# A change to a kernel

A Trainium2 kernel in Tile. Each change is traced through the code before it is run; then its result is given, and at the end why.

## The inputs

The reference program's inputs, by name, type and shape:

~~~text
L0_attn_x: float32 [4, 1024, 256]
L0_attn_w_qkv: float32 [768, 256]
L0_attn_w_proj: float32 [256, 256]
L0_attn_b_proj: float32 [256]
L0_attn_q_gamma: float32 [16]
L0_attn_q_beta: float32 [16]
L0_attn_k_gamma: float32 [16]
L0_attn_k_beta: float32 [16]
L0_ffn_w_gate: int32 [768, 256]
L0_ffn_w_up: int32 [768, 256]
L0_ffn_w_down: int32 [256, 768]
L1_attn_w_qkv: float32 [256, 768]
L1_attn_w_out: float32 [256, 256]
L1_attn_head_scales: float32 [8]
L1_ffn_norm_weight: float32 [256]
L1_ffn_router_weight: float32 [16, 256]
L1_ffn_router_bias: float32 [16]
L1_ffn_fc1_weight: float32 [12, 1024, 256]
L1_ffn_fc1_bias: float32 [12, 1024]
L1_ffn_fc2_weight: float32 [12, 256, 1024]
L1_ffn_fc2_bias: float32 [12, 256]
L1_ffn_constant_vectors: float32 [2, 256]
~~~

## The kernel

This version passes the check below. Parts that the changes do not touch are left out, as marked.

~~~python
from contextlib import ExitStack
import numpy as np
import concourse.bass as bass
import concourse.tile as tile
from concourse import mybir
from concourse._compat import with_exitstack
from concourse.masks import make_identity
F32 = mybir.dt.float32
BF16 = mybir.dt.bfloat16
I32 = mybir.dt.int32
AF = mybir.ActivationFunctionType
ALU = mybir.AluOpType
AX = mybir.AxisListType
PSUM = bass.MemoryType.PSUM
DRAM = bass.MemoryType.DRAM
P = 128
B, S, C = 4, 1024, 256
N = B * S
NT = N // P
TB = S // P
# ... lines 21 to 23 left out
FF1, E, EM, CAP = 1024, 16, 12, 512
ECH = CAP // P
NSLOT = EM * CAP
ROW = C + 4
NEG = -1.0e30
@with_exitstack
def postln_layers_kernel(ctx: ExitStack, tc: tile.TileContext, a: dict, out: bass.AP):
    nc = tc.nc
    const = ctx.enter_context(tc.tile_pool(name="const", bufs=1))
    dram = ctx.enter_context(tc.tile_pool(name="dram", bufs=1, space=DRAM))
    ident = const.tile([P, P], F32, name="ident")
    make_identity(nc, ident)
    mask_w = const.tile([P, 512], BF16, name="mask_w")
    nc.gpsimd.memset(mask_w, 0.0)
    nc.gpsimd.affine_select(
        out=mask_w[:, 384:512],
        in_=mask_w[:, 384:512],
        pattern=[[-1, P]],
        compare_op=ALU.is_ge,
        fill=NEG,
        base=0,
        channel_multiplier=1,
    )
    masked = const.tile([P, 512], BF16, name="masked")
    neg_half = const.tile([P, 1], F32, name="neg_half")
    nc.gpsimd.memset(neg_half, -0.5)
    ident_h = const.tile([P, P], BF16, name="ident_h")
    nc.vector.tensor_copy(ident_h, ident)
    ones_h = const.tile([P, P], BF16, name="ones_h")
# ... lines 53 to 59 stand in the diff
        out=before, in_=before, pattern=[[1, P]], compare_op=ALU.is_gt, fill=0.0, base=0, channel_multiplier=-1
    )
    ones = const.tile([P, P], F32, name="ones")
    nc.gpsimd.memset(ones, 1.0)
    eidx_i = const.tile([P, E], I32, name="eidx_i")
    nc.gpsimd.iota(eidx_i, pattern=[[1, E]], base=-E, channel_multiplier=0)
# ... lines 66 to 72 stand in the diff
    count = const.tile([P, E], F32, name="count")
    nc.gpsimd.memset(count, 0.0)
    spacer = const.tile([P, 1], F32, name="spacer")
    spacer2 = const.tile([P, 1], F32, name="spacer2")
    def transpose_to(dst, src, pool, name, copy):
        n = dst.shape[1]
        pt = pool.tile([P, 512], F32, tag="m", name=name)
        for i in range(n):
            nc.tensor.transpose(pt[:, i * P : (i + 1) * P], src(i), ident)
        copy(dst, pt[:, : n * P].rearrange("p (n q) -> p n q", n=n))
    def inv_std(work, var, n, name, rs=None):
        if rs is None:
            rs = work.tile([P, n], F32, tag="rstd", bufs=4, name=f"rs_{name}")
        nc.gpsimd.tensor_scalar(rs, var, 1e-5, None, ALU.add)
        nc.gpsimd.tensor_tensor(rs, rs, neg_half.to_broadcast([P, n]), ALU.pow)
        return rs
    def normalise(x, mean, rs):
        nc.vector.tensor_scalar(x, x, mean, rs, ALU.subtract, ALU.mult)
    with ExitStack() as main:
# ... lines 92 to 98 left out
        ordered = ExitStack()
        ordered.enter_context(tc.manual_schedule())
        due = []
        now_at = [0]
        def later(n, fn):
            due.append((now_at[0] + n, fn))
# ... lines 105 to 121 left out
        def load_ahead():
            b, j, name = xin_next.pop(0)
            t = fa.tile([P, 2, 256], F32, tag="xin", bufs=2, name=f"xin{name}_{b}_{j}")
            lo = b * S + j * 256
            nc.sync.dma_start(t, a["xT"][:, lo : lo + 256].rearrange("(c p) n -> p c n", p=P))
            xin_here.append(((b, j, name), t))
        def take_xin(b, j, name):
            key, t = xin_here.pop(0)
# ... lines 130 to 133 left out
        w0 = fa.tile([P, 2, 3 * C], F32, name="w0")
# ... lines 135 to 150 left out
        nc.scalar.dma_start(gam.rearrange("p s d -> p (s d)"), a["gamma"].partition_broadcast(P))
        bet = act.tile([P, 2, D0], F32, tag="avs", bufs=2, name="bet")
        nc.scalar.dma_start(bet.rearrange("p s d -> p (s d)"), a["beta"].partition_broadcast(P))
        nc.scalar.activation(spacer, neg_half, AF.Sqrt, scale=-1.0)
        wsum0 = act.tile([P, 2, 16], F32, tag="hT", bufs=1, name="wsum0")
        def centre(pr):
            w4 = w0[:, :, pr * 256 : (pr + 1) * 256].rearrange("p c (h d) -> p c h d", h=16)
            nc.vector.tensor_reduce(wsum0, w4, AX.X, ALU.add)
            nc.vector.tensor_scalar_mul(wsum0, wsum0, -1.0 / D0)
            nc.vector.tensor_tensor(w4, w4, wsum0.unsqueeze(3).to_broadcast([P, 2, 16, D0]), ALU.add)
# ... lines 161 to 165 left out
        for s in range(2):
            k = float(D0) ** -0.5 if s == 0 else 1.0
            c_, s_, b_ = [fa.tile([P, TB, D0], F32, name=f"rope_{n}_{s}") for n in ("gc", "gs", "bt")]
            x_ = fa.tile([P, TB, D0], F32, tag="tmpz", bufs=1, name=f"rope_x_{s}")
            for dst, vec, m in ((c_, gam, k * D0**0.5), (b_, bet, k)):
                nc.vector.tensor_tensor(dst, cosT, vec[:, s : s + 1, :].to_broadcast([P, TB, D0]), ALU.mult)
                nc.vector.tensor_scalar_mul(dst, dst, m)
            for dst, vec, m in ((s_, gam, k * D0**0.5), (x_, bet, k)):
                for to, of in swaps:
                    nc.vector.tensor_tensor(
                        dst[:, :, to], sinT[:, :, to], vec[:, s : s + 1, of].to_broadcast([P, TB, half]), ALU.mult
                    )
                nc.vector.tensor_scalar_mul(dst, dst, m)
            nc.vector.tensor_tensor(b_, b_, x_, ALU.add)
            gc.append(c_)
            gs.append(s_)
            bt.append(b_)
        tokq = []
        for i in range(2):
            tok = fa.tile([P, TB, 4, 32], F32, name=f"tokq_{i}")
            nc.gpsimd.memset(tok, 0.0)
            tokq.append(tok)
# ... lines 188 to 195 left out
        def project_qk(pr):
# ... lines 197 to 201 left out
            def roots(lo, hi):
                r = flat[:, lo:hi]
# ... lines 204 to 206 left out
            def piece(j, big):
# ... lines 208 to 219 left out
                nc.scalar.copy(xr[:, 2 * j : 2 * j + 2].rearrange("p t s h d -> p (t s h d)"), ps)
                def sums():
                    nc.vector.tensor_reduce(
                        flat[:, j * 32 : (j + 1) * 32], sq.rearrange("p (h d) -> p h d", d=D0), AX.X, ALU.add
# ... lines 224 to 233 left out
        def project_v(b):
            def piece(j, big):
# ... lines 236 to 248 left out
                nc.scalar.copy(va0[:, 2 * j : 2 * j + 2, :, 0:D0], ps.rearrange("p (t h d) -> p t h d", t=2, h=H0))
            return [lambda big, j=j: piece(j, big) for j in range(4)]
        qk_d, ss_d, v_d = {}, {}, {}
        for b in range(1, B):
            v_d[b] = dram.tile([P, TB * C], F32, name=f"v_d{b}")
# ... lines 254 to 261 left out
        def stash_qk(b, pr):
            kept = {}
            def piece(j, i, big):
# ... lines 265 to 272 left out
                nc.scalar.copy(x[:, i * 256 : (i + 1) * 256], ps[:, 0:256])
                if i == 0:
                    return
                def squares():
                    sq = act.tile([P, 512], F32, tag="q1", bufs=G1, name=f"sqs_{b}_{pr}_{j}")
                    nc.gpsimd.tensor_tensor(sq, x, x, ALU.mult)
                    ss = kept["ss"][:, j * 32 : (j + 1) * 32]
                    later(1, lambda: nc.vector.tensor_reduce(ss, sq.rearrange("p (h d) -> p h d", d=D0), AX.X, ALU.add))
# ... lines 281 to 287 left out
        def stash_v(b):
            kept = {}
            def piece(j, i, big):
# ... lines 291 to 296 left out
                nc.scalar.copy(x[:, i * 256 : (i + 1) * 256], ps[:, 0:256])
# ... lines 298 to 300 left out
        def load_heads(b, pr):
# ... lines 302 to 307 left out
            def roots(k):
                if k == 0:
                    nc.gpsimd.tensor_scalar(flat, flat, D0 * 1e-6, None, ALU.add)
# ... lines 311 to 314 left out
        def load_v(b):
            def piece(j):
                x = fa.tile([P, 2, 256], F32, tag="xin", bufs=2, name=f"vl_{b}_{j}")
                nc.sync.dma_start(x.rearrange("p c n -> p (c n)"), v_d[b][:, j * 512 : (j + 1) * 512])
                to = va0[:, 2 * j : 2 * j + 2, :, 0:D0]
                later(2, lambda: nc.scalar.copy(to, x.rearrange("p t (h d) -> p t h d", h=H0)))
            return [lambda j=j: piece(j) for j in range(4)]
        class Maxima:
            def __init__(self, b, g, engines=None):
# ... lines 324 to 329 left out
                def rotate(s, u):
                    eng, to_tok = engines[s, u], (self.tok, tokk)[s]
                    ts = slice(4 * u, 4 * u + 4)
                    x = xr[:, ts, s, hs, :]
                    if eng is nc.gpsimd:
# ... lines 335 to 337 left out
                    pool, tag = (fa, "tmpz") if eng is nc.gpsimd else (act, "sg")
                    z = pool.tile([P, 4, 4, D0], F32, tag=tag, bufs=1, name=f"z0_{b}_{g}_{s}_{u}")
                    if (s, u) == (0, 0):
                        eng.memset(self.tok[:, :, :, 16:17], 0.0)
                    for to, of in swaps:
                        eng.tensor_tensor(z[:, :, :, to], x[:, :, :, of], over_heads(gs[s][:, :, to], ts), ALU.mult)
                        yield
                    eng.tensor_tensor(y, x, over_heads(gc[s], ts), ALU.mult)
                    yield
                    eng.tensor_tensor(y, y, z, ALU.add)
                    yield
                    eng.tensor_tensor(y, y, ss[:, ts, s, hs].unsqueeze(3).to_broadcast([P, 4, 4, D0]), ALU.mult)
                    yield
                    eng.tensor_tensor(to_tok[:, ts, :, 0:D0], y, over_heads(bt[s], ts), ALU.add)
# ... lines 352 to 364 left out
            def turn(self, s, u, big=False, name=""):
# ... lines 366 to 371 left out
                nc.scalar.copy((self.kT if s else self.qT)[:, u * 512 : (u + 1) * 512], pt)
# ... lines 373 to 382 left out
            def close(self, u):
                ts = slice(4 * u, 4 * u + 4)
                nc.vector.tensor_tensor(
                    self.tok[:, ts, :, 16], self.part[:, ts, 0, :], self.part[:, ts, 1, :], ALU.min
                )
        class Attend:
# ... lines 389 to 404 left out
            def values(self, i):
# ... lines 406 to 416 left out
                if kt == TB - 1:
                    self.avs[qb] = act.tile([P, 512], F32, tag="avs", bufs=2, name=f"avs0_{self.b}_{self.g}_{qb}")
                    nc.scalar.copy(self.avs[qb], self.av)
            def unload(self, qb, big=False):
# ... lines 421 to 426 left out
                nc.vector.tensor_tensor(
# ... lines 428 to 432 left out
                    ALU.mult,
                )
        xs = {}
        def load_x(b, t):
            x = act.tile([P, C], F32, tag="x", bufs=2 * TB, name=f"x_{b}_{t}")
            nc.sync.dma_start(x, a["x"][(b * TB + t) * P : (b * TB + t + 1) * P, :])
            xs[b, t] = x
            later(4, lambda x=x: nc.gpsimd.tensor_tensor(x, x, b0p, ALU.add))
# ... lines 441 to 443 left out
        def add_residual(b, t, ps, name):
            if t % 2 == 0:
                mvs[b] = act.tile([P, 2, 2], F32, tag="mv", bufs=4, name=f"mv_{name}_{b}_{t}")
            x, mv = xs[b, t], mvs[b]
            nc.vector.tensor_tensor(x, ps, x, ALU.add)
            st = act.tile([P, 6], F32, tag="bnst", bufs=4, name=f"st_{name}_{b}_{t}")
            nc.vector.bn_stats(st, x)
            nc.vector.bn_aggr(mv[:, t % 2], st)
            if t % 2:
                key = (b, t // 2)
                def root():
                    rs = inv_std(act, mv[:, :, 1], 2, f"{name}_{b}_{t}")
                    if name == "a1":
# ... lines 457 to 459 left out
                        nc.gpsimd.tensor_tensor(rr, rs, rs, ALU.mult)
                        nc.gpsimd.tensor_tensor(rr, rr, mv[:, :, 1], ALU.mult)
                        inv_std(act, rr, 2, f"rms_{b}_{t}", rr)
                    def rows():
                        for i in range(2):
                            normalise(xs[b, t - 1 + i], mv[:, i, 0:1], rs[:, i : i + 1])
                        open_rows.discard(key)
                    later(1, rows)
                open_rows.add(key)
# ... lines 469 to 478 left out
        def out_project0(b):
            oTs = {}
            def turn(h, c, big):
                if c == 0:
                    oTs[h] = act.tile([P, 2, 512], F32, tag="hT", bufs=1, name=f"oTa0_{b}_{h}")
# ... lines 484 to 488 left out
                nc.scalar.copy(oTs[h][:, c, :], pt)
# ... lines 490 to 504 left out
        def turn_x(b, j, name, big):
# ... lines 506 to 512 left out
            nc.scalar.copy(d.rearrange("p c n -> p (c n)"), pt)
            return d
        def ffn0(b):
            xT, hT = {}, {}
            def turn(j, big):
                xT[j] = turn_x(b, j, "f", big)
            def gate_up(j, f, big):
                if f == 0:
                    hT[j] = act.tile([P, FF0 // P, 256], F32, tag="hT", bufs=1, name=f"hT_{b}_{j}")
                ps = bank(f"gu_{b}_{j}_{f}", big)
                for i, w in enumerate((wg, wu)):
# ... lines 524 to 532 left out
                nc.scalar.activation(sg, ps[:, 0:256], AF.Tanh, scale=0.5)
                nc.vector.scalar_tensor_tensor(sg, sg, 1.0, ps[:, 0:256], ALU.add, ALU.mult)
                nc.vector.tensor_tensor(hT[j][:, f, :], ps[:, 256:512], sg, ALU.mult)
            def down(j, i, big):
                dn = bank(f"dn_{b}_{j}_{i}", big)
                for f in range(FF0 // P):
                    nc.tensor.matmul(
                        dn[:, :C],
                        hT[j][:, f, i * P : (i + 1) * P],
# ... lines 542 to 545 left out
                add_residual(b, 2 * j + i, dn[:, :C], "f")
            out = [lambda big: turn(0, big)]
            for j in range(4):
                out += [lambda big, j=j, f=f: gate_up(j, f, big) for f in range(FF0 // P)]
                if j < 3:
                    out.append(lambda big, j=j: turn(j + 1, big))
# ... lines 552 to 554 left out
        def late_tile(b, shape, dt, tag, bufs, name):
            if b < B - 2:
                return act.tile(shape, dt, tag=tag, bufs=1, name=name)
            return tail.tile(shape, dt, tag=tag, bufs=bufs, name=name)
        def route(b):
# ... lines 560 to 562 left out
            def logits(j, big):
# ... lines 564 to 575 left out
                routed.add((b, j))
                for i in range(2):
                    t = 2 * j + i
                    nc.vector.scalar_tensor_tensor(
                        lgs[b][:, t, :], pl[:, i * E : (i + 1) * E], rrs[b][:, t : t + 1], rb, ALU.mult, ALU.add
                    )
            tu, lo = [[lambda big, j=j, f=f: f(j, big) for j in range(4)] for f in (turn, logits)]
            return tu, lo
        def dispatch(b, big, part=None):
            n = TB if part is None else TB // 2
            first = 0 if part is None else part * n
            name = f"{b}" if part is None else f"{b}{'ab'[part]}"
            v = {}
            def small(key, w=n, dt=F32):
                v[key] = act.tile([P, w], dt, tag=f"v_{key}", bufs=1, name=f"{key}_{name}")
                return v[key]
            def over_e(t):
                return t.unsqueeze(2).to_broadcast([P, n, E])
            def logits():
                return lgs[b][:, first : first + n, :]
            eidx_b = eidx.unsqueeze(1).to_broadcast([P, n, E])
            rows = slice(b * TB + first, b * TB + first + n)
            def choose(k):
# ... lines 599 to 605 stand in the diff
                        v[key] = act.tile([P, 2, n], F32, tag=f"v_{key}", bufs=1, name=f"{key}_{name}")
                g, i, o = v["g"][:, k], v["ei"][:, k], v["oh", k]
                nc.vector.tensor_reduce(g, lg, AX.X, ALU.max)
                nc.vector.tensor_tensor(o, lg, over_e(g), ALU.is_equal)
                nc.vector.tensor_tensor(o, o, eidx_b, ALU.mult)
                nc.vector.tensor_reduce(i, o, AX.X, ALU.min)
                nc.vector.tensor_tensor(o, eidx_b, over_e(i), ALU.is_equal)
                if k == 0:
                    nc.vector.scalar_tensor_tensor(lg, o, NEG, lg, ALU.mult, ALU.add)
                else:
                    nc.vector.tensor_tensor(v["w"][:, 1], g, v["g"][:, 0], ALU.subtract)
                    nc.vector.memset(v["w"][:, 0], 1.0)
                    nc.scalar.activation(v["w"][:, 1], v["w"][:, 1], AF.Exp)
            def queue():
                both, cum = v["both"], v["cum"]
                nc.vector.tensor_tensor(both, v["oh", 0], v["oh", 1], ALU.add)
                nc.vector.tensor_copy(cum[:, 0], count)
                for t in range(n):
                    nc.vector.tensor_tensor(cum[:, t + 1] if t + 1 < n else count, cum[:, t], both[:, t], ALU.add)
            def prepare():
                ei, none = v["ei"], none_f[:, :, rows]
                nc.vector.tensor_scalar(v["step"], ei, -float(EM), None, ALU.is_ge)
                nc.vector.tensor_scalar(v["at"], ei, float(CAP), float(NSLOT), ALU.mult, ALU.add)
                nc.vector.tensor_tensor(v["at"], v["at"], none, ALU.subtract)
                v["meta"] = meta = act.tile([P, n, 4], F32, tag="v_meta", bufs=1, name=f"meta_{name}")
                nc.vector.tensor_copy(meta[:, :, 0], ei[:, 0])
                nc.vector.tensor_copy(meta[:, :, 3].bitcast(I32), tok_i[:, rows])
            def positions():
                v["pos"] = pos = bank(f"pos_{name}", big)[:, : n * E]
                nc.tensor.matmul(pos, before, v["both"].rearrange("p t e -> p (t e)"), start=True, stop=False)
                nc.tensor.matmul(pos, ones, v["cum"].rearrange("p t e -> p (t e)"), start=False, stop=True)
            def places():
                nc.vector.tensor_copy(v["both"].rearrange("p t e -> p (t e)"), v["pos"])
            def slots():
                pk, keep, w = v["pk"], v["keep"], v["w"]
                none = none_f[:, :, rows]
                for k, scr in enumerate((logits(), v["cum"])):
                    nc.vector.tensor_tensor(scr, v["both"], v["oh", k], ALU.mult)
                    nc.vector.tensor_reduce(pk[:, k], scr, AX.X, ALU.add)
                nc.vector.tensor_scalar(keep, pk, float(CAP), None, ALU.is_lt)
                nc.vector.tensor_tensor(w, w, keep, ALU.mult)
                nc.vector.tensor_tensor(keep, keep, v["step"], ALU.mult)
                nc.vector.tensor_tensor(pk, pk, v["at"], ALU.add)
                nc.vector.tensor_tensor(pk, pk, keep, ALU.mult)
                v["si"] = si = act.tile([P, 2, n], I32, tag="v_si", bufs=2, name=f"si_{name}")
                nc.vector.tensor_tensor(si, pk, none, ALU.add)
            def weights():
                gs, gz, w, meta = small("gs"), small("gz"), v["w"], v["meta"]
                nc.vector.tensor_tensor(gs, w[:, 0], w[:, 1], ALU.add)
                nc.vector.tensor_scalar(gz, gs, 0.0, None, ALU.is_le)
                nc.vector.tensor_tensor(gs, gs, gz, ALU.add)
                nc.vector.reciprocal(gs, gs)
                nc.vector.tensor_tensor(w, w, gs.unsqueeze(1).to_broadcast([P, 2, n]), ALU.mult)
                nc.vector.tensor_tensor(meta[:, :, 1], w[:, 0], w[:, 1], ALU.subtract)
                nc.vector.tensor_copy(meta[:, :, 2], w[:, 1])
            def shares():
                v["we"] = we = act.tile([P, n, 3], F32, tag="v_we", bufs=3, name=f"we_{name}")
                wo = v["oh", 1][:, :, 1:4]
                for k, t in enumerate((we, wo)):
                    nc.vector.tensor_tensor(
                        t, v["oh", k][:, :, 1:4], v["w"][:, k].unsqueeze(2).to_broadcast([P, n, 3]), ALU.mult
                    )
                nc.vector.tensor_tensor(we, we, wo, ALU.add)
                if b < B - 2:
                    v["cv"] = fa.tile([P, 2, C], F32, tag="xin", bufs=2, name=f"cv_{name}")
                else:
                    v["cv"] = cvs
                    return
# ... lines 674 to 680 stand in the diff
                nc.vector.scalar_tensor_tensor(
                    staged(t // 2)[:, t % 2, 0:C], xs[b, u], rrs[b][:, u : u + 1], nw, ALU.mult, ALU.mult
                )
            def ends(i):
                nc.vector.tensor_copy(staged(i)[:, :, C:ROW], v["meta"][:, 2 * i : 2 * i + 2, :])
            def send(t):
                for k in range(2):
                    nc.gpsimd.memset(spacer, 0.0)
                    ins = nc.gpsimd.indirect_dma_start(
                        out=disp_d,
                        out_offset=bass.IndirectOffsetOnAxis(ap=v["si"][:, k, t : t + 1], axis=0),
                        in_=v["st", t // 2][:, t % 2, :],
                        in_offset=None,
                    )
                    for other in sent:
                        tc.declare_no_dep(ins.ins, other, reason="different rows")
                    sent.append(ins.ins)
            def base(t, k):
                x, u = xs[b, first + t], first + t
                vec = v["cv"][:, k - 1] if k else v["st", t // 2][:, t % 2, 0:C]
                nc.vector.scalar_tensor_tensor(x, vec, v["we"][:, t, k : k + 1], x, ALU.mult, ALU.add)
                if k == 2:
                    based.append(nc.sync.dma_start(acc_rows[:, b * TB + u, :], x).ins)
# ... lines 704 to 708 left out
            bases = [[lambda t=t, k=k: base(t, k) for k in range(3)] for t in range(n)]
# ... lines 710 to 712 left out
            if b < B - 2:
                out += [at_once(queue, prepare), at_once(positions, places), slots, at_once(weights, shares)]
                for t in range(n):
                    out.append(rows_[t] if t % 2 else at_once(ends_[t // 2], rows_[t]))
# ... lines 717 to 720 left out
        sent, based = [], []
        must = mybir.DependencyInfo(mybir.DependencyClass.Sync, mybir.DependencyReason.DATA)
        def load_rows(e, dm):
            n = ECH if e else 1
            for c in range(0, ECH, n):
                lo = e * CAP + c * P
                ins = nc.sync.dma_start(
                    dm[:, c : c + n], disp_d[lo : lo + n * P, :].rearrange("(c p) d -> p c d", p=P)
                )
                for other in sent:
                    tc.add_manual_dep(ins.ins, other.name, must, reason="rows of all tokens")
        qTs, kTs, va1 = {}, {}, {}
        def project1(b):
            xT = {}
            def turn(j, big):
                if j == 0:
# ... lines 737 to 739 left out
                    va1[b] = act.tile([P, TB, C], F32, tag="va1", bufs=1, name=f"va1_{b}")
                xT[j] = turn_x(b, j, "a", big)
            def piece(j, s, big):
# ... lines 743 to 750 left out
                if s == 2:
                    nc.scalar.copy(va1[b][:, 2 * j : 2 * j + 2, :].rearrange("p t c -> p (t c)"), ps)
                else:
                    for g in range(G1):
                        to = (qTs, kTs)[s][b, g][:, j * 256 : (j + 1) * 256]
                        nc.scalar.copy(to, ps[:, g * 256 : (g + 1) * 256])
            out = []
            for j in range(4):
                out.append(lambda big, j=j: turn(j, big))
# ... lines 760 to 762 left out
        class Maxima1:
# ... lines 764 to 767 left out
            def unit(self, t, u):
# ... lines 769 to 781 left out
                for h in range(4):
                    part = self.part[:, t, u, h : h + 1]
                    if diag:
                        nc.vector.tensor_tensor_reduce(
                            masked[:, :n], scs[h][:, :n], mask_w[:, 512 - n :], -1.0, -NEG, ALU.add, ALU.min, part
# ... lines 787 to 789 left out
            def split(self, u):
# ... lines 791 to 794 left out
                for k in range(3):
                    nc.vector.tensor_copy(nm3[:, :, :, k], m)
                    if k < 2:
                        nc.vector.tensor_tensor(m, m, nm3[:, :, :, k], ALU.subtract)
# ... lines 799 to 805 left out
        class Attend1:
            def __init__(self, m, oT):
                self.m, self.oT, self.b, self.g, self.pes = m, oT, m.b, m.g, {}
            def scores(self, i):
# ... lines 810 to 825 left out
                for hp in range(2):
# ... lines 827 to 829 left out
                    if kt >= 4 * qb:
                        d = pe[:, :, off : off + P]
                        nc.gpsimd.affine_select(
                            out=d,
                            in_=d,
                            pattern=[[0, 2], [1, P]],
                            compare_op=ALU.is_ge,
                            fill=0.0,
                            base=0,
                            channel_multiplier=-1,
                        )
                    pes.append(pe)
                self.pes[i] = pes
            def values(self, i):
# ... lines 844 to 850 left out
                for k, av in enumerate(self.av):
# ... lines 852 to 860 left out
                if kt == 4 * qb + 3:
# ... lines 862 to 865 left out
                    nc.scalar.copy(rc, self.av[1])
                    nc.scalar.copy(vs, self.av[0])
                    def divide(k):
                        q = slice(k * P, (k + 1) * P)
                        nc.vector.reciprocal(rc[:, q], rc[:, q])
                        to = self.oT[:, self.g, qb * 512 + k * P : qb * 512 + (k + 1) * P]
                        nc.gpsimd.tensor_tensor(to, vs[:, q], rc[:, q], ALU.mult)
# ... lines 873 to 876 left out
        def first_units(b):
            oq0[b] = act.tile([P, TB, C], F32, tag="oq", bufs=2, name=f"oq0_{b}")
            last = None
            for g in range(G0):
# ... lines 881 to 883 left out
                for i in range(16):
                    for hp in range(2):
# ... lines 886 to 893 left out
                        if hp == 0:
                            if i > 0:
                                at.values(i - 1)
                            elif last is not None:
                                last.values(15)
                            if i == 3:
                                groups[n].turn(0, 1, name="a")
                            if i == 5 and last is not None:
                                last.unload(1)
# ... lines 903 to 908 left out
                    if i == 0:
                        groups[n].close(1)
# ... lines 911 to 915 left out
                    if i == 8 and mx is not None:
                        mx.close(0)
                    yield
                last = at
            last.values(15)
            def end(big):
                last.unload(1, big)
            ends[b] = end
        def second_units(b):
# ... lines 925 to 932 left out
            last, to_turn = None, []
            for n in many:
                sc = scores.pop(0) if len(ahead) < 19 else None
                turns, to_turn = to_turn, []
                todo = [ahead.pop(0) for _ in range(n)]
                def maxima():
                    h, g, k = todo.pop(0)
                    mx[g].unit(*halves[h][k])
                    if k == len(halves[h]) - 1:
                        mx[g].split(h)
                        to_turn.append((g, h))
# ... lines 944 to 948 left out
                if last is not None:
                    at[last[0]].values(last[1])
                last = sc
# ... lines 952 to 957 left out
            at[last[0]].values(last[1])
        def weave(units, n, pieces, big, mid=(), at=0, side=(), side_at=0, rate=1):
            mid, side = list(mid), list(side)
            done, total = 0, len(pieces) + len(mid)
            for u, _ in enumerate(units):
                tick()
                for _ in range(rate if u >= side_at else 0):
                    if side:
                        side.pop(0)()
                if u >= at and mid:
                    mid.pop(0)(big)
                    done += 1
                    continue
                left = len(pieces)
                while left and (done < total * (u + 1) // n):
                    pieces.pop(0)(big)
                    done, left = done + 1, left - 1
# ... lines 975 to 980 left out
        def straight(pieces):
            for k, piece in enumerate(pieces):
# ... lines 983 to 985 left out
        first = project_qk(0)
        straight(first[:2])
# ... lines 988 to 991 left out
        straight(first[2:])
# ... lines 993 to 1000 left out
        b0p = wp.tile([P, C], F32, name="b0p")
        nc.sync.dma_start(b0p, a["b0p"].partition_broadcast(P))
        w0p = wp.tile([P, 2, C], F32, name="w0p")
        nc.sync.dma_start(w0p, a["w0p"].rearrange("(c p) f -> p c f", p=P))
        def dequant(src, name, n, scale):
            w = wp.tile([P, n, 2 * FF0 // n], F32, name=name)
            parts = []
            def load():
                wi = act.tile([P, n, 2 * FF0 // n], I32, tag="hT", bufs=1, name=f"{name}_i")
                nc.sync.dma_start(wi, a[src].rearrange("(c p) f -> p c f", p=P))
                parts.append(wi.rearrange("p c f -> p (c f)"))
            def convert(k):
# ... lines 1013 to 1015 left out
                later(1, lambda: nc.vector.tensor_scalar_mul(wf, wf, scale))
# ... lines 1017 to 1020 left out
        w1k = wp.tile([P, 2, C], F32, name="w1k")
        nc.sync.dma_start(w1k, a["w1k"].rearrange("(c p) f -> p c f", p=P))
        w1v = wp.tile([P, 2, C], F32, name="w1v")
        nc.sync.dma_start(w1v, a["w1v"].rearrange("(c p) f -> p c f", p=P))
        w1o = wp.tile([P, 2, C], F32, name="w1o")
        nc.sync.dma_start(w1o, a["w1o"].rearrange("(c p) f -> p c f", p=P))
        dirs = wp.tile([P, H1, 3], F32, name="dirs")
        nc.sync.dma_start(dirs.rearrange("p h d -> p (h d)"), a["dirs"].partition_broadcast(P))
        hsc = wp.tile([P, H1], F32, name="hsc")
        nc.sync.dma_start(hsc, a["hs"].partition_broadcast(P))
# ... lines 1031 to 1033 left out
        def geometric(c):
            if c == 0:
                nc.vector.tensor_tensor(dhs, dirs, hsc.unsqueeze(2).to_broadcast([P, H1, 3]), ALU.mult)
            nc.vector.tensor_tensor(wdir, w1q[:, c, :, 0:3], dirs, ALU.mult)
            nc.vector.tensor_reduce(wsum, wdir, AX.X, ALU.add)
            nc.vector.tensor_tensor(wdir, dhs, wsum.unsqueeze(2).to_broadcast([P, H1, 3]), ALU.mult)
            nc.vector.tensor_scalar_mul(w1q[:, c], w1q[:, c], float(D1) ** -0.5)
            nc.vector.tensor_tensor(w1q[:, c, :, 0:3], w1q[:, c, :, 0:3], wdir, ALU.add)
# ... lines 1042 to 1044 left out
        nc.sync.dma_start(rb, a["rb"].partition_broadcast(P))
        nwc = wp.tile([P, 2], F32, name="nwc")
        nc.sync.dma_start(nwc, a["nwc"])
        nw = wp.tile([P, C], F32, name="nw")
        nc.sync.dma_start(nw, a["nw"].partition_broadcast(P))
        def router():
            nc.vector.tensor_tensor(wr, wr, nwc.unsqueeze(2).to_broadcast([P, 2, E]), ALU.mult)
        empty = {}
        def empty_slots(e):
            if e < 0:
                empty["z"] = z = act.tile([P, ECH, ROW], F32, tag="hT", bufs=1, name="empty")
                nc.gpsimd.memset(z, 0.0)
                none = act.tile([P, ECH], I32, tag="v_none", bufs=1, name="none")
                nc.gpsimd.iota(none, pattern=[[P, ECH]], base=N, channel_multiplier=1)
                nc.gpsimd.tensor_copy(z[:, :, ROW - 1].bitcast(I32), none)
            elif e < EM:
                to = disp_d[e * CAP : (e + 1) * CAP, :].rearrange("(c p) d -> p c d", p=P)
                nc.scalar.dma_start(to, empty["z"])
            else:
                rest = acc_d[N : N + CAP, :].rearrange("(c p) d -> p c d", p=P)
                based.append(nc.sync.dma_start(rest, empty["z"][:, :, 0:C]).ins)
# ... lines 1066 to 1070 left out
        for k, i in enumerate((0, 2, 4, 6, 1, 3, 5, 7, *range(8, 16))):
# ... lines 1072 to 1079 left out
            if k == 8:
                groups[0].close(0)
# ... lines 1082 to 1086 left out
            if 8 <= k < 12:
                second.pop(0)(True)
            else:
                early.pop(0)(False)
        prep = [lambda t=t: load_x(0, t) for t in range(TB)] + [lambda: geometric(0), lambda: geometric(1), router]
        prep += [lambda: empty_slots(-1)] + [lambda: None] * 3 + [lambda e=e: empty_slots(e) for e in range(EM + 1)]
# ... lines 1093 to 1101 left out
        def second_end(b):
            tu, lo = route(b)
            out = [wait] * 3 + out_project1(b) + [wait, tu[0], wait]
            return out + [lo[0], tu[1], wait, lo[1], tu[2], wait, lo[2], tu[3], wait, lo[3]]
        cut = 19
# ... lines 1107 to 1134 left out
        only_first.close()
        mw = ctx.enter_context(tc.tile_pool(name="mw", bufs=1, side="right"))
        tail = ctx.enter_context(tc.tile_pool(name="tail", bufs=1, side="right"))
        def load_expert(e, engine):
            f1 = mw.tile([P, 2, FF1], F32, tag="f1", bufs=2, name=f"f1_{e}")
            nc.sync.dma_start(f1, a["fc1"][e].rearrange("(c p) f -> p c f", p=P))
            f2 = mw.tile([P, FF1 // P, C], F32, tag="f2", bufs=2, name=f"f2_{e}")
            engine.dma_start(f2, a["fc2"][e].rearrange("(c p) f -> p c f", p=P))
            return f1, f2
        loaded = [load_expert(e, nc.sync) for e in range(2)]
        cvs = tail.tile([P, 2, C], F32, name="cvs")
        nc.sync.dma_start(cvs.rearrange("p k c -> p (k c)"), a["cv"].partition_broadcast(P))
        b1 = mw.tile([P, EM, FF1 // P], F32, name="b1")
        nc.sync.dma_start(b1.rearrange("p e f -> p (e f)"), a["b1"])
        b2 = mw.tile([P, EM, C], F32, name="b2")
        nc.sync.dma_start(b2.rearrange("p e c -> p (e c)"), a["b2"].partition_broadcast(P))
        weave(second_units(2), 29, first_end(3) + ffn0(3), True)
        out2, (tu2, lo2) = out_project1(2), route(2)
        proj, out3, (tu, lo) = project1(3), out_project1(3), route(3)
# ... lines 1154 to 1179 left out
        for u, step in enumerate(sends2):
            plan[18 + u].append(step)
        for u, step in enumerate(sums2[1:]):
            plan[20 + u // 3].append(step)
        for u, p in ((16, out3[0]), (17, out3[1]), (19, tu[0]), (20, lo[0]), (20, tu[1]), (21, lo[1])):
            plan[u].append(lambda p=p: p(True))
# ... lines 1186 to 1192 left out
        for u, _ in enumerate(second_units(3)):
            tick()
            for fn in plan[u]:
                fn()
        for _ in range(3):
            tick()
        out3[2](True)
        tick()
        out3[3](True)
        tick()
        tu[2](True)
        tick()
        lo[2](True)
        tu[3](True)
        lo[3](True)
        assert not due
        steps, rows, ends_, sends, sums = dispatch(3, True, 1)
        for step in sends3[1:] + steps[:5] + rows[:1] + steps[5:] + ends_ + rows[1:] + sends:
            step()
        nc.scalar.activation(spacer2, ones[:, 0:1], AF.Gelu)
        dm0 = tail.tile([P, ECH, ROW], F32, name="dm0")
# ... lines 1214 to 1235 stand in the diff
            transpose_to(
                dmT[:, c, :].rearrange("p (n q) -> p n q", n=ECH),
# ... lines 1238 to 1245 stand in the diff
                for c in range(2):
                    nc.tensor.matmul(
                        ph[:, i * CAP : (i + 1) * CAP],
                        f1[:, c, (f + i) * P : (f + i + 1) * P],
                        dmT[:, c, :],
                        start=c == 0,
                        stop=c == 1,
                    )
            for i in range(2):
# ... lines 1255 to 1268 stand in the diff
                in_=yo[:, c, :],
                in_offset=None,
                compute_op=ALU.add,
            )
            for other in added[e + 1]:
                tc.declare_no_dep(ins.ins, other, reason="different rows")
# ... lines 1275 to 1319 stand in the diff
    half = D0 // 2
    inv_freq = f(1.0) / np.power(f(10000.0), np.arange(half, dtype=f) / f(half))
    ang = np.outer(np.arange(S, dtype=f), inv_freq).astype(f)
    cos, sin = np.cos(ang).astype(f), np.sin(ang).astype(f)
    dirs = np.array([[(h >> 2 & 1) * 2 - 1, (h >> 1 & 1) * 2 - 1, (h & 1) * 2 - 1] for h in range(H1)], f)
    dirs = (dirs / np.sqrt(f(3.0))).astype(f)
    w1 = np.asarray(i["L1_attn_w_qkv"])
    w0 = np.asarray(i["L0_attn_w_qkv"]).T
    w0 = np.concatenate([w0[:, k : k + C // 2] for k in (0, C, C // 2, C + C // 2)] + [w0[:, 2 * C :]], 1)
    arrays = {
        "x": x,
        "xT": x.T,
        "w0qkv": w0,
        "w0p": np.asarray(i["L0_attn_w_proj"]).T,
        "b0p": np.asarray(i["L0_attn_b_proj"]),
        "gamma": np.concatenate([np.asarray(i["L0_attn_q_gamma"]), np.asarray(i["L0_attn_k_gamma"])]),
        "beta": np.concatenate([np.asarray(i["L0_attn_q_beta"]), np.asarray(i["L0_attn_k_beta"])]),
        "cos": np.concatenate([cos, cos], 1),
# ... lines 1338 to 1341 left out
        "w1q": w1[:, :C],
        "w1k": w1[:, C : 2 * C],
        "w1v": w1[:, 2 * C :],
# ... lines 1345 to 1352 left out
        "b1": np.asarray(i["L1_ffn_fc1_bias"]).reshape(EM, FF1 // P, P).transpose(2, 0, 1).reshape(P, -1),
# ... lines 1354 to 1358 left out
def kernel(**inputs):
# ... lines 1360 to 1367 left out
    out = nc.dram_tensor("out_0", (N, C), F32, kind="ExternalOutput").ap()
# ... lines 1369 to 1371 left out
    return r.results[0]["out_0"].reshape(B, S, C)
~~~

## The check

Each version is built for the chip and then run in the instruction-level simulator with its race detector on. The run must end, and the outputs must be finite and agree with the reference within bounds. A version can fail by a data race, a semaphore race, a deadlock, NaN or inf, wrong values, a read of memory that it has not written, or a refusal by the build. The simulator fills memory that was never written with NaN and refuses most reads of bytes that still belong to an earlier tile. Tile gives a tile its slot at its first write; tiles of one tag take their slots in the order in which the code first writes them, while other ready work may be reordered; a deadlock over slots is found when the kernel is built. The race detector takes semaphore waits and drains, with what follows from them, as order. Queue order serves between TensorE's matmuls and transposes, except in the row-tile case below; on another engine it does not order a compute instruction's write after an earlier compute instruction's read, whatever the distance. It also counts as data races, when nothing orders them, two engines on one PSUM bank and 32-partition quadrant, reads included; two matmuls from different row tiles of one tiling mode into one bank and quadrant; and two Pool instructions in which different Q7 cores both read or both write the same 16 partitions, the cores being counted from each operand's start partition. A wait on an engine's compute instruction covers its earlier compute instructions. Most reads of SBUF or PSUM bytes last written under another tensor's name are refused, padding included.

## Change 1, to the kernel above

~~~diff
--- before.py
+++ after.py
@@ -53,7 +53,7 @@
     nc.gpsimd.memset(ones_h, 1.0)
     disp_d = dram.tile([NSLOT + 2 * N, ROW], F32, name="disp_d")
     acc_d = dram.tile([N + CAP, C], F32, name="acc_d")
-    acc_rows = acc_d[0:N, :].rearrange("(p t) d -> p t d", t=NT)
+    acc_rows = acc_d[0:N, :].rearrange("(t p) d -> p t d", p=P)
     before = const.tile([P, P], F32, name="before")
     nc.gpsimd.memset(before, 1.0)
     nc.gpsimd.affine_select(
@@ -66,7 +66,7 @@
     eidx = const.tile([P, E], F32, name="eidx")
     nc.vector.tensor_copy(eidx, eidx_i)
     tok_i = const.tile([P, NT], I32, name="tok_i")
-    nc.gpsimd.iota(tok_i, pattern=[[1, NT]], base=0, channel_multiplier=NT)
+    nc.gpsimd.iota(tok_i, pattern=[[P, NT]], base=0, channel_multiplier=1)
     none_f = const.tile([P, 2, NT], F32, name="none_f")
     for k in range(2):
         nc.vector.tensor_scalar_add(none_f[:, k], tok_i, float(NSLOT + k * N))
@@ -599,7 +599,7 @@
                 assert (b, (first + n) // 2 - 1) in routed
                 lg = logits()
                 if k == 0:
-                    t = late_tile(b, [P, 2, ROW], F32, "xn", 12, f"oh_{name}").rearrange("p i d -> p (i d)")
+                    t = late_tile(b, [P, 2, ROW], F32, "xn", 10, f"oh_{name}").rearrange("p i d -> p (i d)")
                     for i, key in enumerate((("oh", 0), ("oh", 1), "both", "cum")):
                         v[key] = t[:, i * n * E : (i + 1) * n * E].rearrange("p (t e) -> p t e", t=n)
                     for key in ("g", "ei", "pk", "keep", "w", "step", "at"):
@@ -674,7 +674,7 @@
                 nc.sync.dma_start(v["cv"].rearrange("p k c -> p (k c)"), a["cv"].partition_broadcast(P))
             def staged(i):
                 if ("st", i) not in v:
-                    v["st", i] = late_tile(b, [P, 2, ROW], F32, "xn", 12, f"row_{name}_{i}")
+                    v["st", i] = late_tile(b, [P, 2, ROW], F32, "xn", 10, f"row_{name}_{i}")
                 return v["st", i]
             def row(t):
                 u = first + t
@@ -1214,22 +1214,67 @@
         load_rows(0, dm0)
         for step in sums3[1:] + sums:
             step()
-        ordered.close()
     ps_big = ctx.enter_context(tc.tile_pool(name="ps_ph", bufs=2, space=PSUM))
     ps_av = ctx.enter_context(tc.tile_pool(name="ps_py", bufs=2, space=PSUM))
     ps_m = ctx.enter_context(tc.tile_pool(name="ps_pt", bufs=2, space=PSUM))
     mo = ctx.enter_context(tc.tile_pool(name="mo", bufs=1))
+    GRP = 4
+    stored, normed = [], []
+    def load_result(t0):
+        x = mo.tile([P, GRP, C], F32, tag="xo", bufs=NT // GRP, name=f"xo_{t0}")
+        ins = nc.sync.dma_start(x, acc_rows[:, t0 : t0 + GRP, :])
+        for other in added[EM - 1]:
+            tc.add_manual_dep(ins.ins, other.name, must, reason="the experts' rows")
+        return x
+    def moments(x, mv, name):
+        st = mo.tile([P, 6], F32, tag="bnst", bufs=4, name=f"st_o_{name}")
+        nc.vector.bn_stats(st, x)
+        nc.vector.bn_aggr(mv, st)
+    def statistics(x, t0):
+        mv = mo.tile([P, GRP, 2], F32, tag="mvo", bufs=4, name=f"mvo_{t0}")
+        for t in range(GRP):
+            moments(x[:, t], mv[:, t], t0 + t)
+        rs = inv_std(mo, mv[:, :, 1], GRP, f"o_{t0}")
+        sh = mo.tile([P, GRP], F32, tag="sho", bufs=4, name=f"sho_{t0}")
+        nc.gpsimd.tensor_scalar(sh, mv[:, :, 0], -1.0, None, ALU.mult)
+        nc.gpsimd.tensor_tensor(sh, sh, rs, ALU.mult)
+        normed.append((x, mv, rs, sh, t0))
+    def finish():
+        x, mv, rs, sh, t0 = normed.pop(0)
+        for t in range(GRP):
+            if t == GRP - 1:
+                normalise(x[:, t], mv[:, t, 0:1], rs[:, t : t + 1])
+            else:
+                nc.scalar.activation(x[:, t], x[:, t], AF.Identity, bias=sh[:, t : t + 1], scale=rs[:, t : t + 1])
+        to = out[t0 * P : (t0 + GRP) * P, :].rearrange("(t p) d -> p t d", p=P)
+        stored.append(nc.sync.dma_start(to, x).ins)
+    def fill_empty(e, dm):
+        one = mo.tile([P, ROW], F32, name="one")
+        ins = nc.sync.dma_start(one, disp_d[e * CAP, :].partition_broadcast(P))
+        for other in sent:
+            tc.add_manual_dep(ins.ins, other.name, must, reason="rows of all tokens")
+        to, gap, to_i = [mo.tile([P, ECH], dt, name=n) for n, dt in (("to", F32), ("gap", F32), ("to_i", I32))]
+        first = mo.tile([P, 1], F32, name="first")
+        nc.vector.tensor_copy(first, one[:, C + 3 : C + 4].bitcast(I32))
+        nc.vector.tensor_scalar(first, first, float(N - 1), None, ALU.min)
+        nc.vector.tensor_copy(to, dm[:, :, C + 3].bitcast(I32))
+        nc.vector.tensor_scalar(gap, to, float(N), None, ALU.is_ge)
+        for c in range(ECH):
+            nc.vector.scalar_tensor_tensor(
+                dm[:, c, : C + 3], one[:, : C + 3], gap[:, c : c + 1], dm[:, c, : C + 3], ALU.mult, ALU.add
+            )
+        away = mo.tile([P, ECH], F32, name="away")
+        nc.vector.tensor_scalar(away, to, first, -1.0, ALU.subtract, ALU.mult)
+        nc.vector.tensor_tensor(away, away, gap, ALU.mult)
+        nc.vector.tensor_tensor(to_i, to, away, ALU.add)
+        return to_i
     added = [[]]
-    rows = [dm0]
-    for e in range(EM):
-        f1, f2 = loaded[e]
+    rows, dmTs, ws = {0: dm0}, {}, {}
+    def turn_rows(e):
         dm = rows[e]
-        dmT = mo.tile([P, 2, CAP], F32, tag="dmT", bufs=2, name=f"dmT_{e}")
-        hT = mo.tile([P, FF1 // P, CAP], F32, tag="hTm", bufs=2, name=f"hTm_{e}")
-        if e + 1 < EM:
-            rows.append(mo.tile([P, ECH, ROW], F32, tag="dm", bufs=2, name=f"dm_{e + 1}"))
-            load_rows(e + 1, rows[-1])
-        w = mo.tile([P, ECH], F32, tag="w", bufs=2, name=f"w_{e}")
+        pool, tag = (mo, dict(tag="dmT", bufs=2)) if e else (tail, {})
+        dmTs[e] = dmT = pool.tile([P, 2, CAP], F32, name=f"dmT_{e}", **tag)
+        ws[e] = w = mo.tile([P, ECH], F32, tag="w", bufs=2, name=f"w_{e}")
         nc.vector.scalar_tensor_tensor(w, dm[:, :, C], float(e - EM), dm[:, :, C + 1], ALU.is_equal, ALU.mult)
         nc.vector.tensor_tensor(w, w, dm[:, :, C + 2], ALU.add)
         for c in range(2):
@@ -1238,8 +1283,26 @@
                 lambda i: dm[:, i, c * P : (c + 1) * P],
                 ps_m,
                 f"ptd_{e}_{c}",
-                nc.any.tensor_copy if e else nc.scalar.copy,
+                nc.scalar.copy,
             )
+    turn_rows(0)
+    for e in range(EM):
+        last = e == EM - 1
+        f1, f2 = loaded[e]
+        dm, dmT = rows[e], dmTs[e]
+        hT = mo.tile([P, FF1 // P, CAP], F32, tag="hTm", bufs=2, name=f"hTm_{e}")
+        if last:
+            xl = mo.tile([P, ECH, C], F32, name="xl")
+            for c in range(ECH):
+                ins = nc.gpsimd.indirect_dma_start(
+                    out=xl[:, c, :],
+                    out_offset=None,
+                    in_=acc_d,
+                    in_offset=bass.IndirectOffsetOnAxis(ap=to_i[:, c : c + 1], axis=0),
+                )
+                for other in added[e]:
+                    tc.add_manual_dep(ins.ins, other.name, must, reason="the same rows")
+            xo = [load_result(t0) for t0 in range(0, NT, GRP)]
         for f in range(0, FF1 // P, 2):
             ph = ps_big.tile([P, S], F32, tag="big", name=f"ph_{e}_{f}")
             for i in range(2):
@@ -1255,14 +1318,42 @@
                 nc.scalar.activation(
                     hT[:, f + i, :], ph[:, i * CAP : (i + 1) * CAP], AF.Gelu, bias=b1[:, e, f + i : f + i + 1]
                 )
+            if f == 0 and not last:
+                if 0 < e:
+                    loaded.append(load_expert(e + 1, nc.scalar))
+                rows[e + 1] = mo.tile([P, ECH, ROW], F32, tag="dm", bufs=2, name=f"dm_{e + 1}")
+                load_rows(e + 1, rows[e + 1])
+        if e == EM - 2:
+            to_i = fill_empty(e + 1, rows[e + 1])
+        for k in range(6 if last else 0):
+            statistics(xo[k], k * GRP)
+            if k:
+                finish()
         yo = mo.tile([P, ECH, C], F32, tag="yo", bufs=2, name=f"yo_{e}")
         added.append([])
         for c in range(ECH):
+            if c == ECH - 1 and not last:
+                turn_rows(e + 1)
             py = ps_av.tile([P, 512], F32, tag="av", name=f"py_{e}_{c}")
             for f in range(FF1 // P):
                 nc.tensor.matmul(py[:, :C], hT[:, f, c * P : (c + 1) * P], f2[:, f, :], start=f == 0, stop=f == FF1 // P - 1)
+            w = ws[e][:, c : c + 1]
             nc.vector.tensor_tensor(yo[:, c, :], py[:, :C], b2[:, e, :], ALU.add)
-            nc.vector.tensor_scalar_mul(yo[:, c, :], yo[:, c, :], w[:, c : c + 1])
+            if last:
+                x = xl[:, c, :]
+                nc.vector.scalar_tensor_tensor(x, yo[:, c, :], w, x, ALU.mult, ALU.add)
+                mv = mo.tile([P, 2], F32, tag="mvl", bufs=2, name=f"mvl_{c}")
+                moments(x, mv, f"l{c}")
+                rs = inv_std(mo, mv[:, 1:2], 1, f"l_{c}")
+                normalise(x, mv[:, 0:1], rs)
+                if c < 2:
+                    statistics(xo[6 + c], (6 + c) * GRP)
+                    finish()
+                if c == 1:
+                    finish()
+                continue
+            nc.vector.tensor_scalar_mul(yo[:, c, :], yo[:, c, :], w)
+            nc.gpsimd.memset(spacer, 0.0)
             ins = nc.gpsimd.indirect_dma_start(
                 out=acc_d,
                 out_offset=bass.IndirectOffsetOnAxis(ap=dm[:, c, C + 3 : C + 4].bitcast(I32), axis=0),
@@ -1275,45 +1366,20 @@
             for other in added[e] if e else based:
                 tc.add_manual_dep(ins.ins, other.name, must, reason="the same rows")
             added[e + 1].append(ins.ins)
-        if e + 2 < EM:
-            loaded.append(load_expert(e + 2, nc.scalar))
-    GRP = 4
-    xo = []
-    for t0 in range(0, NT, GRP):
-        x = mo.tile([P, GRP, C], F32, tag="xo", bufs=NT // GRP, name=f"xo_{t0}")
-        ins = nc.sync.dma_start(x, acc_rows[:, t0 : t0 + GRP, :])
+    for c in range(ECH):
+        nc.gpsimd.memset(spacer, 0.0)
+        ins = nc.gpsimd.indirect_dma_start(
+            out=out,
+            out_offset=bass.IndirectOffsetOnAxis(ap=to_i[:, c : c + 1], axis=0),
+            in_=xl[:, c, :],
+            in_offset=None,
+        )
+        for other in stored:
+            tc.add_manual_dep(ins.ins, other.name, must, reason="the rows' last form")
         for other in added[EM]:
-            tc.add_manual_dep(ins.ins, other.name, must, reason="all experts' rows")
-        xo.append(x)
-    done = []
-    def finish(x, mv, rs, sh, t0):
-        last = t0 + GRP == NT
-        for t in range(GRP):
-            if t == GRP - 1 or (last and t % 2):
-                normalise(x[:, t], mv[:, t, 0:1], rs[:, t : t + 1])
-            else:
-                nc.scalar.activation(x[:, t], x[:, t], AF.Identity, bias=sh[:, t : t + 1], scale=rs[:, t : t + 1])
-            if t % 2 and last:
-                lo = t0 + t - 1
-                eng = nc.sync if t == 1 else nc.scalar
-                eng.dma_start(out[lo * P : (lo + 2) * P, :].rearrange("(t p) d -> p t d", p=P), x[:, t - 1 : t + 1])
-        if not last:
-            nc.sync.dma_start(out[t0 * P : (t0 + GRP) * P, :].rearrange("(t p) d -> p t d", p=P), x)
-    for k, x in enumerate(xo):
-        t0 = k * GRP
-        mv = mo.tile([P, GRP, 2], F32, tag="mvo", bufs=4, name=f"mvo_{t0}")
-        for t in range(GRP):
-            st = mo.tile([P, 6], F32, tag="bnst", bufs=4, name=f"st_o_{t0 + t}")
-            nc.vector.bn_stats(st, x[:, t])
-            nc.vector.bn_aggr(mv[:, t], st)
-        rs = inv_std(mo, mv[:, :, 1], GRP, f"o_{t0}")
-        sh = mo.tile([P, GRP], F32, tag="sho", bufs=4, name=f"sho_{t0}")
-        nc.gpsimd.tensor_scalar(sh, mv[:, :, 0], -1.0, None, ALU.mult)
-        nc.gpsimd.tensor_tensor(sh, sh, rs, ALU.mult)
-        done.append((x, mv, rs, sh, t0))
-        if len(done) > 1:
-            finish(*done.pop(0))
-    finish(*done.pop())
+            tc.declare_no_dep(ins.ins, other, reason="different rows, or the same values")
+        added[EM].append(ins.ins)
+    ordered.close()
 def _arrays(i):
     f = np.float32
     x = np.asarray(i["L0_attn_x"]).reshape(N, C)
~~~

### Trace

1. Hunks in order.
 - `acc_rows` and `tok_i` change token numbering from `p*NT + t` to `t*P + p`.
 - Tag `xn` goes from 12 to 10 buffers (two sites).
 - `ordered.close()` moves to the end.
 - New or rewritten helpers: `load_result`, `moments`, `statistics`, `finish`, `fill_empty`, `turn_rows`. New tiles: `one`, `to`, `gap`, `to_i`, `first`, `away`, `xl`, `mvl`, and `dmT_0` in `tail`.
 - The PSUM to SBUF copy becomes `nc.scalar.copy`.
 - Expert 11 gathers its `acc_d` rows into `xl`, finishes them in SBUF and scatters to `out`. The other rows are loaded and stored during expert 11.
 - Weight loads move to `f == 0`; a spacer memset precedes each accumulate.
 - The old final loop goes.

2. Numbering. `load_x` takes rows `(b*TB+t)*P + p`. The new iota gives `P*t + p`, and the new `acc_rows` puts `(p,t)` at row `t*P+p`. For t=0, 17, 31 and p=5 these are 5, 2181, 3973 on both sides. Store and load both use `acc_rows`, and `out[t0*P : ...]` has the same form. `none_f` adds 6144 and 10240, so the largest index is 10240+4095=14335, inside 6144+8192=14336 rows.

3. Tag `xn`. One use is `oh`, 4*n*16 floats: 512 of 520 at n=8. Batch 2 needs 5 tiles if whole or 6 if halved; batch 3 needs 3+3. The total is 11 or 12, so at most two late `row_3b` tiles reuse slots. Those hold batch 2's first tiles. Their printed readers, `sends2` and `sums2[1:]`, sit in `plan`, run before `dispatch(3, True, 1)`; no reader of a batch 2 tile is seen after it. The split of batch 2 is in omitted lines, but either count gives this result.

4. Space. `tail` loses 2*2080=4160 bytes and gains `dmT_0`, 2*512*4=4096: a net 64 fewer. In `mo`: dmT 8192, hTm 32768, dm 8320, yo 8192, xo 32768 as before, plus xl 4096 and `one` 1040 and small tiles, about 96 KB. `mw` is about 45 KB. Growth is small and main's pools are closed by then. PSUM: two tiles of 4 KB take 4 banks, plus 2 and 2, which is 8.

5. Can fixed order deadlock? At e=1, f=0, `load_expert(2, nc.scalar)` takes expert 0's f1/f2 slots, whose matmuls were all written earlier. At e=10 expert 11 is loaded; `loaded` then has 12 entries. `dm_{e+1}` takes the slot of `dm_{e-1}`, last read by the scatters of e-1, also earlier. `turn_rows(e+1)` precedes the last `py`: PE transposes wait on `load_rows` and on scalar copies, and neither waits on that `py`. Tag `w` has two slots: ws[e] and ws[e+1] live together, ws[e-1] is finished. At expert 11 vector statistics wait on DMAs that wait on expert 10's adds; all eight Gelus are already written. No cycle. `nc.any` no longer occurs there.

6. Is the gather complete? At e=11 `added` has indices 0..11, and both `added[e]` and `added[EM-1]` are expert 10's four adds. Each of those waits on expert 9's, back to `based`. Gather and `load_result` take manual Sync dependencies on them. The Trainium skill's DMA page says only a completion semaphore orders DMAs, and that is what these dependencies supply. The 16 chunks' worth of older scatters follow through the chain.

7. `fill_empty`. `one` reads slot 0 of expert 11 after every `sent`; the empty fill of `disp_d` is a tracked tile write. Empty slots carry index N+P*c+p and zeros in columns 0..258. `gap`=1 there, so `dm` becomes `one`'s row; for a filled slot the product is 0 and `dm` stays. Column 259, the integer bits, is excluded. `away=(to-first)*-1*gap`, so an index 4200 with first=37 gives -4163, sum 37. All values are below 2^24, which is exact on VectorE. If slot 0 is empty, `first`=min(N,4095)=4095 and w=0, so row 4095 merely gets its own normal result. Each index is below N, so gather and scatter stay in bounds.

8. Is `dm_11` changed before its transpose? `fill_empty` is written at e=10 before the `py` loop, and `turn_rows(11)` comes at c=3. `ws[11]` is computed there too, from the filled metadata: (ei == -1)*meta1 + meta2, the old form.

9. Are all eight groups finished? k=0..5 gives six statistics and five finishes. c=0: group 6, one finish. c=1: group 7, two finishes. Total eight, so `stored` has 8 entries. `rstd` allocation number 9 (o_28) needs the slot of number 5 (o_20) at worst, finished at c=0. `mvo` has at most two live. `xl` chunk c is normalised before its scatter; DMA tracking of the tile gives that read its wait.

10. Final scatters to `out`. Each has a Sync dependency on all stores, so the last form of expert 11's rows lands after. The four scatters have no order among themselves. If expert 11 has empty slots, chunk 0 and a later chunk can both name row `first`. The Trainium skill's DMA page says one of several duplicate writes within one DMA lands. Do the writers agree? Each copy has the same dm row, the same gathered acc row, the same weights and the same K order, so any landing write has the right value. This is a plain copy, not an accumulate, so no sum is lost.

11. Would the detector count that overlap? Earlier scatters used distinct rows, including N+P*c+p, so they do not settle it. It depends on whether expert 11 has empties and whether data-dependent rows are compared despite `declare_no_dep`. The printed lines decide neither. The suspicion stays open as a possible B.

12. Operands. The new Pool compute reads only SBUF; `mv`, `rs`, `sh` are SBUF tiles. VectorE reads one PSUM input in `py[:, :C]` plus `b2`. `to_i` is int32 written from fp32, like `v_si`. The scatter offset is int32 and all Pool operands start at partition 0.

13. Weighing. Ordering, slots, numbering and filling all close. The riskiest access is the four unordered scatters to `out` that may share a row; values close by identical operands, and order against the stores closes by `for other in stored`. A race report on the duplicates is the leading failure. The forecast is a pass, with that reservation.

Verdict before the run: it passes the check (chance of passing: 70 in 100).

### Result

The version failed with a data race.

~~~text
RaceCondition: Single-core race (core 0)
WRITE(out_0) without proper synchronization with prior op WRITE(out_0) that updates DMASW0_49 to 240, but this WRITE only waited on DMASW0_49 >= 224. Both are SDMA packets (numbered per (queue, engine) ring, over the whole run, in the order their producers registered them): prior is packet #112 on SWDGE queue 0 (qPoolDynamic) engine 0; current is packets on SWDGE queue 0 (qPoolDynamic) engines 8,9,10,11,12,13,14,15 (#114 on engine 0): one is a single packet on engine 0 and the other is sprayed over several engines, of which that one is not known to move, alone, the bytes both touch, so no ring [cut]
Prior Instruction I-19796 :  PL DMACopy wait:S[DMAHW0_49]>=480 out=[dt.float32@out_0_set:[[256, 4096], [1, 256]]] in=[dt.float32@xl_19467_set:[[1024, 128], [1, 256]], dt.int32@to_i_19375_set:[[4, 128], [1, 1]], R[Pool_last_index_19794]] queue=qPoolDynamic mode=Copy oob_is_err=True cce_op=AluOpType.bypass single_packet=False ant_dge_precooked=False  update:S[DMASW0_49]+=16
Current Instruction I-19804 :  PL DMACopy out=[dt.float32@out_0_set:[[256, 4096], [1, 256]]] in=[dt.float32@xl_19467_set+512:[[1024, 128], [1, 256]], dt.int32@to_i_19375_set+2:[[4, 128], [1, 1]], R[Pool_last_index_19802]] queue=qPoolDynamic mode=Copy oob_is_err=True cce_op=AluOpType.bypass single_packet=False ant_dge_precooked=False  update:S[DMASW2_49]+=16
~~~

## Trying a fix

Step 11 left this open: I-19796 is chunk 0's scatter (`to_i`, no offset), I-19804 chunk 2's (`to_i` +2), which waited only for DMASW0_49 >= 224, not 240. `declare_no_dep` removes the order; a completion wait between scatters must supply it. The message is cut after "no ring".

~~~diff
--- before.py
+++ after.py
@@ -1378,5 +1378,5 @@
             tc.add_manual_dep(ins.ins, other.name, must, reason="the rows' last form")
         for other in added[EM]:
-            tc.declare_no_dep(ins.ins, other, reason="different rows, or the same values")
+            tc.add_manual_dep(ins.ins, other.name, must, reason="empty slots repeat a row")
         added[EM].append(ins.ins)
     ordered.close()
~~~

Each final scatter now waits for the full completion of the earlier ones, so chunk 2 waits for DMASW0_49 at 240 and chunk 3 for chunk 2. No cycle arises, since each waits only on earlier work, and no space is added. Repeats of row `first` inside one scatter remain; they carry equal values, but a check of packets within one DMA could still object. That is the main risk, and it looks smaller than the fault closed. Chance of passing: 82 in 100.

The patched version passed the check.

The pass confirms that the missing order between the final scatters was the fault; the patched version was not run on a chip. The patch cures it with a wait for every earlier scatter's completion, needed because which chunks repeat a row depends on the data. It gives up the overlap of the four scatters. Rows repeated inside one scatter remain, and the check accepted them.

## Why change 1 failed

By the check's text, semaphore waits and drains give order, and equal values are no exception. Queue place gives none between writes: within one ring a write after an earlier write is unordered, and so is anything across engines. Before the change no indirect DMA wrote `out`; its stores covered disjoint rows.

On a chip the copies carry the same bytes, so whichever lands is right; only the checker objects (not run on a chip).

The trace in hindsight. Step 11 went wrong. Step 10 had already named the pair, yet step 11 left it open with "The printed lines decide neither", and step 13, which wrongly counts ordering among what closes, turned that into a pass. Whether `declare_no_dep` excuses an overlap is not in doubt: it removes a wait, and the check's text counts order and makes no exception for equal values.

Whether the last expert has empty slots does depend on the data, but `fill_empty` exists for that case, and adding `away` sends every empty slot to the one row `first`. The overlap was designed in. The accumulates of one expert were safe because they send empties to distinct rows `N+P*c+p`; those of different experts, which share these rows, are ordered by the waits on `added[e]`.

Other corrections: in step 6 the older accumulates number 40 (experts 0 to 9, four each), not 16. In step 9, tag `rstd` also serves the `l_` tiles: `o_28` is allocation 10 and `o_20` is number 6, while number 9 is `l_1`. The slot conclusion still holds.

To carry over. When a change can make two DMAs write one row, as where padding indices of an indirect DMA are redirected to a real row, check whether a wait orders them. A `declare_no_dep` justified by "the same values" leaves a write-write race for the checker unless something else orders the writes.
